# A change to a kernel

A Trainium2 kernel in raw Bass. Each change is traced through the code before it is run; then its result is given, and at the end why.

## The inputs

From the reference program:

~~~python
kernel_name = 'mk_xattn_seq_d4_seqx_r4_88f8f2'
~~~

The reference program's inputs, by name, type and shape:

~~~text
x: float32 [32, 128, 1024]
ctx_4096: float32 [32, 128, 1024]
mask_Bx1x4096_ff1: float32 [32, 1, 1024]
L0_xattn_W_in: float32 [384, 128]
L0_xattn_b_in: float32 [384]
L0_xattn_W_out: float32 [128, 128]
L0_xattn_b_out: float32 [128]
L1_xattn_Wq: float32 [1024, 1024]
L1_xattn_Aq: float32 [1024, 16]
L1_xattn_Bq: float32 [16, 1024]
L1_xattn_Wk: float32 [1024, 256]
L1_xattn_Ak: float32 [1024, 16]
L1_xattn_Bk: float32 [16, 256]
L1_xattn_Wv: float32 [1024, 256]
L1_xattn_Av: float32 [1024, 16]
L1_xattn_Bv: float32 [16, 256]
L1_xattn_Wo: float32 [1024, 1024]
L1_xattn_Ao: float32 [1024, 16]
L1_xattn_Bo: float32 [16, 1024]
L2_xattn_W_in: float32 [384, 128]
L2_xattn_b_in: float32 [384]
L2_xattn_W_out: float32 [128, 128]
L2_xattn_b_out: float32 [128]
L3_xattn_W1: float32 [6, 6]
L3_xattn_g1: float32 [6]
L3_xattn_b1: float32 [6]
L3_xattn_W2: float32 [3, 6]
L3_xattn_g2: float32 [3]
L3_xattn_b2: float32 [3]
L3_xattn_W3: float32 [1, 3]
L3_xattn_g3: float32 [1]
L3_xattn_b3: float32 [1]
~~~

## The kernel

This version passes the check below. Parts that the changes do not touch are left out, as marked.

~~~python
import numpy as np
import concourse.bass as bass
from concourse import mybir
from contextlib import ExitStack
B, C, T = 32, 128, 1024
H0, CHUNK = 8, 64
D0 = C // H0
NH, NKV = 32, 8
HD = T // NH
R = 16
LORA = 32.0 / 16.0
KNN = 30
EPS = 1e-5
NEG = -1.0e9
TINY = 1e-20
P = 128
NT = T // P
KC = T // P
# ... lines 19 to 32 stand in the diff
            return stack.enter_context(nc.sbuf_tensor(name, shape, dt))
        def sem(name):
# ... lines 35 to 43 stand in the diff
        Wk = arena[:, o:o + KC * 256].rearrange("p (k n) -> p k n", k=KC); o += KC * 256
# ... lines 45 to 52 stand in the diff
        V2flat = reg[:, 2 * T:4 * T].rearrange("p (c e d) -> p c e d", e=2, d=D0)
        hT = reg[:, 2 * T:3 * T].rearrange("p (k n) -> p k n", k=KC)
        V1 = reg[:, 3 * T:3 * T + 256]
        kexp = sb("kexp", [P, 2048])
        OT = sb("OT", [P, T])
        ctxT = sb("ctxT", [P, NT, P])
        S = [sb(f"S{n}", [P, T]) for n in range(2)]
        ET = sb("ET", [P, T])
        rel = OT[:, 0:3 * PAIRS].rearrange("p (a n) -> p a n", a=3)
        tmp = [w[:, 2 * PAIRS * n:2 * PAIRS * (n + 1)].rearrange("p (a n) -> p a n", a=2)
               for w, n in ((S[0], 0), (S[0], 1), (S[1], 0), (S[1], 1), (X1, 0))]
        pd = [sb(f"pd{n}", [P, T]) for n in range(2)]
        gbuf = [sb(f"gbuf{n}", [P, KNN, ROW]) for n in range(2)]
        mb = sb("mb", [P, 512])
        maskT = sb("maskT", [P, T])
        m8 = sb("m8", [P, 8 * ROUNDS])
        idx = sb("idx", [P, NT, 8 * ROUNDS], u32)
        idxp = sb("idxp", [P, 2, NT, KNN], u32)
        crd = sb("crd", [P, NT, KNN, 4])
        own = sb("own", [P, NT, 4])
        sph = sb("sph", [P, 3, PAIRS])
        WL = [sb(f"WL{n}", [P, 4 * P]) for n in range(2)]
        bL = sb("bL", [P, 2, 4])
        bqs = sb("bqs", [P, 2])
        bof = sb("bof", [P, 2])
        con = sb("con", [P, consts.shape[1]])
# ... lines 79 to 84 left out
        eps = con[:, 270:271]
        ones_row = con[0:1, 271:399]
        mean_w = con[:, 399:527]
        xxcol = sb("xxcol", [P, NT])
        mx = sb("mx", [P, 16])
        sm = sb("sm", [P, 16])
        bst = sb("bst", [P, 2, 6])
# ... lines 92 to 98 stand in the diff
        loraB = gbuf[1][0:R, :, :].rearrange("p a b -> p (a b)")[:, 1024:3584]
        def pb(name, n):
            return stack.enter_context(nc.psum_tensor(name, [P, 512 * n], f32))
        SC = [pb("SCA", 2), pb("SCB", 2)]
        TP = pb("TP", 2)
        PD = pb("PD", 1)
        MISC = pb("MISC", 1)
        w_ld, lora_ps, lora_done, bo_ps, prep_done = (sem(n) for n in (
            "w_ld", "lora_ps", "lora_done", "bo_ps", "prep_done"))
        ctx_ld, x_ld, mask_ld, x3_st, table_st, sph_st = (sem(n) for n in (
            "ctx_ld", "x_ld", "mask_ld", "x3_st", "table_st", "sph_st"))
        rows_in = [sem(f"rows_in{n}") for n in range(2)]
        rows_st = [sem(f"rows_st{n}") for n in range(2)]
        ctxT_ready, xx_ready, pd_ready, q_ready, k_ready, v_ready, v1_ready, hT_ready = (sem(n) for n in (
            "ctxT_ready", "xx_ready", "pd_ready", "q_ready", "k_ready", "v_ready", "v1_ready", "hT_ready"))
        scores_ready, probsT_ready, av_ready, oproj_ready, x3T_ready = (sem(n) for n in (
            "scores_ready", "probsT_ready", "av_ready", "oproj_ready", "x3T_ready"))
        sq_done, xx_evac, ctxT_evac, pd_evac, q_evac, k_evac, v1_evac, hT_evac = (sem(n) for n in (
            "sq_done", "xx_evac", "ctxT_evac", "pd_evac", "q_evac", "k_evac", "v1_evac", "hT_evac"))
        kexp_done, exp_done, et_evac, ot_evac, std_done, tab_done, sqrt_done, atan_done = (sem(n) for n in (
            "kexp_done", "exp_done", "et_evac", "ot_evac", "std_done", "tab_done", "sqrt_done", "atan_done"))
        dve_step, v2_evac, front_done, probs_done, topk_done, oproj_used, xl_done, var_done = (sem(n) for n in (
            "dve_step", "v2_evac", "front_done", "probs_done", "topk_done", "oproj_used", "xl_done", "var_done"))
# ... lines 122 to 155 stand in the diff
            A(tmp[0][:, :, :], tmp[0][:, :, :], ACT.Sqrt).then_inc(sqrt_done, 1)
            act.wait_ge(atan_in, i + 1)
            A(tmp[2][:, :, :], tmp[2][:, :, :], ACT.Arctan).then_inc(atan_done, 1)
        ROUNDS_AT = (1, 1, 1, 1, 1, 1, 1, 1, 0, 1, 1, 0)
        DIST_AT = {0: (2, 0), 1: (2, 1), 4: (4, 1), 5: (5, 0), 6: (5, 1), 7: (6, 0), 8: (7, 1)}
        NORMS_AT = {9: 0, 10: 1, 11: 2}
        BLK = stack.enter_context(nc.Block())
        waited = sem("waited")
        def settle(eng):
            eng.sem_inc(waited, 1)
        WCHUNKS = [(W, kc, w) for W, w in ((Wq, T), (Wk, NKV * HD), (Wv, NKV * HD), (Wo, T)) for kc in range(KC)]
# ... lines 167 to 171 left out
        def _(sp):
            for W, d in ((Wq, wq), (Wk, wk), (Wv, wv), (Wo, wo)):
                sp.dma_start(W, d.rearrange("(k p) n -> p k n", p=P)).then_inc(w_ld, 16)
            for n in range(4):
                sp.dma_start((loraA[:, 1024 * n:1024 * n + 1024] if n < 3 else loraO), at[n, :, :]).then_inc(w_ld, 16)
            for (lo, hi), d in (((0, 1024), bq), ((1024, 1280), bk), ((1280, 1536), bv), ((1536, 2560), bo)):
                sp.dma_start(loraB[:, lo:hi], d).then_inc(w_ld, 16)
            for n in range(2):
                sp.dma_start(WL[n][:, 0:384], w_in[n, :, :]).then_inc(w_ld, 16)
            sp.dma_start(WL[0][:, 384:512], w_out[0, :, :]).then_inc(w_ld, 16)
            sp.dma_start(WL[1][:, 384:512], w_out[1, :, :]).then_inc(w_ld, 16)
            sp.dma_start(bL[:, :, :], b_qkv).then_inc(w_ld, 16)
# ... lines 184 to 207 stand in the diff
                        sp.wait_ge(agg_ready, i * NT + NBUF)
                        sp.dma_start(X0[:, :], x3_dram[i, :, :]).then_inc(x3_ld, 16)
                    sp.wait_ge(agg_ready, i * NT + t + 1)
                    sp.dma_start(rbuf[t % NBUF].rearrange("p k r -> p (k r)"),
                                 rows_dram[t][i, :, :]).then_inc(rows_ld[t % NBUF], 16)
            sp.wait_ge(out_st, 16 * (NB + 1))
        @BLK.gpsimd
        def _(pool):
            nc.gpsimd.memset(crd[:, :, :, :], 0.0).then_inc(crd_done, 1)
            for n in range(2):
                pool.sem_inc(rows_st[n], 16)
            pool.wait_ge(prep_done, 1)
            nc.gpsimd.memset(gbuf[1][:, :, C:ROW], 0.0).then_inc(crd_done, 1)
            pool.wait_ge(crd_done, 2)
            pool.sem_inc(crd_done, NT)
            with pool.Fori(0, NB // 2) as pair:
                for odd in range(2):
# ... lines 225 to 227 left out
                    for t in range(NT):
# ... lines 229 to 231 left out
                        settle(pool)
                        for k in range(KNN):
                            nc.gpsimd.indirect_dma_start(
                                gbuf[n][:, k, :], None, table[odd],
                                bass.IndirectOffsetOnAxis(ap=idxp[:, odd, t, k:k + 1], axis=0)).then_inc(rows_in[n], 16)
                            if k == COPY_AFTER:
                                if t == 0:
                                    pool.wait_ge(rows_st[1], i * (16 * NT // 2) + 16)
                                else:
                                    pool.wait_ge(rows_in[1 - n], i * (NT // 2 * KNN * 16) + (t + 1) // 2 * KNN * 16)
# ... lines 242 to 244 left out
                                nc.gpsimd.tensor_copy(crd[:, (t - 1) % NT, :, :],
                                                      gbuf[1 - n][:, :, C:ROW]).then_inc(crd_done, 1)
            pool.wait_ge(rows_in[1], NB * NT // 2 * KNN * 16)
            settle(pool)
            nc.gpsimd.tensor_copy(crd[:, NT - 1, :, :], gbuf[1][:, :, C:ROW]).then_inc(crd_done, 1)
        @BLK.tensor
        def _(pe):
            mm = nc.tensor.matmul
# ... lines 253 to 264 left out
            def norms(b, part):
# ... lines 266 to 275 left out
            def distance(b, t, h):
# ... lines 277 to 281 left out
                mm(PD[:, :], ones_row, xxrow[0:1, h * 512:(h + 1) * 512], start=False, stop=True).then_inc(pd_ready, 1)
# ... lines 283 to 286 left out
            with pe.Fori(0, NB) as i:
                def groups(l, scores, values):
# ... lines 289 to 393 left out
                def scores1(g):
                    score_bank(1, g)
                    for b in range(2):
                        c = 2 * g + b
                        last = mm(SC[g % 2][:, b * 512:(b + 1) * 512], q_sb[:, c * P:(c + 1) * P],
                                  kexp[:, (c // 4) * 512:(c // 4 + 1) * 512], start=True, stop=True)
                    last.then_inc(scores_ready, 1)
                def values1(g):
                    for b in range(2):
                        c = 2 * g + b
                        for j in range(4):
                            h = c // 4 * 4 + j
                            last = mm(MISC[32 * j:32 * j + 32, b * P:(b + 1) * P], V1[:, h * HD:(h + 1) * HD],
                                      ET[:, b * 512 + j * P:b * 512 + (j + 1) * P], start=True, stop=True)
                    last.then_inc(av_ready, 1)
                groups(1, scores1, values1)
                for h in range(2):
                    for c in range(KC):
                        last = mm(SC[0][:, h * 512:(h + 1) * 512], OT[:, c * P:(c + 1) * P],
                                  Wo[:, c, h * 512:(h + 1) * 512], start=(c == 0), stop=(c == KC - 1))
                last.then_inc(oproj_ready, 1)
                chunk_attention(2)
                for h in range(2):
                    distance(i + 1, 0, h)
                pe.wait_ge(xl_done, i * 3 + 3)
                for t in range(NT):
# ... lines 420 to 429 stand in the diff
                    pe.wait_ge(weighted, i * NT + t + 1)
                    pe.wait_ge(agg_used, i * NT + t + 1)
                    for k in range(KNN - FOLD):
                        mm(SC[t % 2][:, 0:P], rbuf[t % NBUF][:, k, 0:C], ident, start=(k == 0), stop=False)
                    if t == 0:
                        pe.wait_ge(x3_ld, i * 16 + 16)
                    mm(SC[t % 2][:, 0:P], ident, X0[:, t * P:(t + 1) * P], start=False, stop=True)\
                        .then_inc(agg_ready, 1)
        @BLK.scalar
        def _(act):
            A = nc.scalar.activation
            act.sem_inc(x3_st, 16)
            act.sem_inc(table_st, 16)
            act.wait_ge(w_ld, N_WLD)
            for n in range(2):
                A(bqs[:, n:n + 1], bL[:, n, 0:1], ACT.Copy, scale=0.25)
            act.dma_start(ctx[:, :], ctx_in[0, :, :]).then_inc(ctx_ld, 16)
            def norms(b, part):
                act.wait_ge(xx_ready, b * 3 + part + 1)
                if part < 2:
                    A(xxrow[0:1, part * 512:(part + 1) * 512], PD[0:1, :], ACT.Copy).then_inc(xx_evac, 1)
                else:
                    A(xxcol[:, :], PD[:, 0:NT], ACT.Copy).then_inc(xx_evac, 1)
                    act.wait_ge(xx_evac, b * 3 + 3)
            def distance(b, t, h):
# ... lines 455 to 457 left out
                A(pd[t % 2][:, h * 512:(h + 1) * 512], PD[:, :], ACT.Identity,
                  bias=xxcol[:, t:t + 1], scale=2.0).then_inc(pd_evac, 1)
            act.wait_ge(ctx_ld, 16)
            A(X0[:, :], ctx[:, :], ACT.Square).then_inc(sq_done, 1)
# ... lines 462 to 465 left out
            with act.Fori(0, NB // 2) as pair:
                for odd in range(2):
                    i = pair * 2 + odd
                    def groups(l, expand, scale):
                        for g in range(4):
# ... lines 471 to 476 left out
                            A(S[g % 2][:, :], S[g % 2][:, :], ACT.Exp, scale=scale).then_inc(exp_done, 1)
                            if n in DIST_AT:
                                distance(i, *DIST_AT[n])
                            if n == 8:
                                act.dma_start(ctx[:, :], ctx_in[(i + 1) % NB, :, :]).then_inc(ctx_ld, 16)
                            if n == 9:
                                act.wait_ge(ctx_ld, i * 16 + 32)
                                act.wait_ge(pd_evac, i * 16 + 16)
                                A(X0[:, :], ctx[:, :], ACT.Square).then_inc(sq_done, 1)
# ... lines 486 to 488 left out
                            A(ET[:, :], TP[:, :], ACT.Copy).then_inc(et_evac, 1)
                            act.wait_ge(av_ready, i * 12 + n + 1)
                            A(OT[:, g * 256:(g + 1) * 256], MISC[:, 0:256], ACT.Copy).then_inc(ot_evac, 1)
                    def chunk_attention(l):
                        b = l // 2
                        act.wait_ge(k_ready, i * 3 + l + 1)
                        A(kT, SC[1][:, :], ACT.Identity, bias=bL[:, b, 1:2]).then_inc(k_evac, 1)
                        distance(i, *((6, 1) if l else (1, 0)))
                        act.wait_ge(k_evac, i * 3 + l + 1)
                        def expand(g):
                            for h in range(H0):
                                last = A(kexp[:, h * 256:(h + 1) * 256], kT[:, g * 256:(g + 1) * 256], ACT.Copy,
                                         scale=headmask[:, h:h + 1])
                            last.then_inc(kexp_done, 1)
                        expand(0)
                        for half in range(2):
# ... lines 505 to 510 left out
                            if half == 0:
                                act.wait_ge(q_ready, i * 3 + l + 1)
                                A(q_sb, SC[0][:, :], ACT.Identity, bias=bqs[:, b:b + 1], scale=0.25).then_inc(q_evac, 1)
                        distance(i, *((7, 0) if l else (1, 1)))
                        if l == 0:
                            act.wait_ge(x3_st, i * 16 + 16)
                            act.dma_start(X0[:, :], x_in[i, :, :]).then_inc(x_ld, 16)
                            act.wait_ge(ctxT_ready, i + 1)
                            act.wait_ge(own_saved, i + 1)
                            A(ctxT[:, :, :].rearrange("p t c -> p (t c)"), TP[:, :], ACT.Copy).then_inc(ctxT_evac, 1)
# ... lines 521 to 527 left out
                        A(std[:, :], mv[:, 1:2], ACT.Sqrt, bias=eps).then_inc(std_done, 1)
                    mrow = mask_in[i, :, :]
                    halves = mrow.rearrange("a (c h k) -> a c h k", h=2, k=CHUNK)
                    for h in range(2):
                        act.dma_start(mb[64 * h:64 * h + 64, :].rearrange("p (c k) -> p c k", k=CHUNK),
                                      halves[0, :, h, :].partition_broadcast(64)).then_inc(mask_ld, 16)
                    act.dma_start(maskT[:, :], mrow[0, :].partition_broadcast(P)).then_inc(mask_ld, 16)
                    chunk_attention(0)
                    act.wait_ge(k_ready, i * 3 + 2)
                    halves = kexp.rearrange("p (c j t) -> p c j t", c=4, j=4)[:, 0:2, :, :]
                    for j in range(4):
                        last = A(halves[:, :, j, :], SC[1][:, 0:256].rearrange("p (c t) -> p c t", c=2), ACT.Copy,
                                 scale=quadmask[:, j:j + 1])
                    last.then_inc(k_evac, 1)
                    act.wait_ge(v1_ready, i + 1)
                    A(V1, MISC[:, 0:256], ACT.Copy).then_inc(v1_evac, 1)
                    distance(i, 3, 1)
                    act.wait_ge(hT_ready, i + 1)
                    A(hT.rearrange("p k n -> p (k n)"), TP[:, :], ACT.Copy).then_inc(hT_evac, 1)
                    act.wait_ge(q_ready, i * 3 + 2)
                    A(q_sb, SC[0][:, :], ACT.Copy).then_inc(q_evac, 1)
                    distance(i, 4, 0)
                    act.wait_ge(k_evac, i * 3 + 2)
                    def expand1(g):
                        act.sem_inc(kexp_done, 1)
                    expand1(0)
                    groups(1, expand1, float(HD) ** -0.5)
# ... lines 555 to 557 left out
                    act.dma_start(x3_dram[i, :, :], X0[:, :]).then_inc(x3_st, 16)
                    act.wait_ge(table_st, i * 16 + 16)
                    act.wait_ge(x3T_ready, i + 1)
                    A(tab[:, :, 0:C], TP[:, :].rearrange("p (t c) -> p t c", t=NT), ACT.Copy).then_inc(tab_done, 1)
                    A(tab[:, :, C:ROW], ctxT[:, :, 0:4], ACT.Copy).then_inc(tab_done, 1)
                    act.wait_ge(tab_done, i * 2 + 2)
# ... lines 564 to 600 stand in the diff
                act.wait_ge(out_st, i * 16 + 16)
                for t in range(NT):
                    act.wait_ge(agg_ready, i * NT + t + 1 + NBUF)
                    A(X1[:, t * P:(t + 1) * P], SC[t % 2][:, 0:P], ACT.Copy).then_inc(agg_used, 1)
                act.wait_ge(agg_used, i * NT + NT + 2)
                act.dma_start(out[i, :, :], X1[:, :]).then_inc(out_st, 16)
        @BLK.vector
        def _(dve):
            V = nc.vector
            dve.sem_inc(sph_done, 1)
# ... lines 611 to 613 left out
            for n, (W, kc, w) in enumerate(WCHUNKS):
                dve.wait_ge(lora_ps, n + 1)
                V.scalar_tensor_tensor(W[:, kc, :], SC[n % 2][:, 0:w], LORA, W[:, kc, :],
                                       ALU.mult, ALU.add).then_inc(lora_done, 1)
            dve.wait_ge(lora_done, len(WCHUNKS))
            dve.wait_ge(bo_ps, 1)
            V.tensor_tensor(bof[:, :], MISC[:, 0:2], bL[:, :, 3], ALU.add).then_inc(prep_done, 1)
            dve.wait_ge(prep_done, 1)
            def relative(i):
                dve.wait_ge(crd_done, i * NT + 3)
                for c in range(3):
                    last = V.tensor_tensor(rel[:, c, :].rearrange("p (t k) -> p t k", t=NT), crd[:, :, :, c],
                                           own[:, :, c].unsqueeze(2).broadcast_to([P, NT, KNN]), ALU.subtract)
# ... lines 627 to 630 left out
            def spherical(i, step):
# ... lines 632 to 639 left out
                dve.wait_ge(sph_st, i * 16 + 16)
# ... lines 641 to 651 left out
                V.tensor_tensor(num[:, :, :], num[:, :, :], r_xy[:, :, :], ALU.mult).then_inc(atan_in, 1)
# ... lines 653 to 667 left out
                dve.sem_inc(sph_done, 1)
            dve.sem_inc(sph_st, 16)
            with dve.Fori(0, NB) as i:
                chain = [0]
                def step(ins):
                    chain[0] += 1
                    ins.then_inc(dve_step, 1)
                    dve.wait_ge(dve_step, i * DVE_STEPS + chain[0])
# ... lines 676 to 691 left out
                def groups(l, front, keys):
                    for g in range(4):
# ... lines 694 to 703 left out
                        rows = T // keys
# ... lines 705 to 709 left out
                def chunk_attention(l, x_res, y):
                    b = l // 2
                    def front(g, s):
                        rows = s[:, :].rearrange("p (b h k) -> p b h k", b=2, h=H0)
                        bias = mb[:, g * 128:(g + 1) * 128].rearrange("p (b k) -> p b k", b=2)
# ... lines 715 to 726 left out
                    if l:
                        dve.wait_ge(topk_done, i * NT + NT)
                        V.tensor_copy(idxp[:, i % 2, :, :], idx[:, :, 0:KNN]).then_inc(idxp_done, 1)
# ... lines 730 to 740 left out
                    V.bn_aggr(mv[:, :], bst[:, :, :].rearrange("p a b -> p (a b)")).then_inc(var_done, 1)
# ... lines 742 to 754 left out
                def front1(g, s):
                    sc = SC[g % 2][:, :].rearrange("p (r k) -> p r k", k=P)
                    step(V.reduce_max(mx[:, 0:8], sc, AX.X))
                    V.tensor_tensor(s[:, :].rearrange("p (r k) -> p r k", k=P), sc,
                                    mx[:, 0:8].unsqueeze(2).broadcast_to([P, 8, P]), ALU.subtract)\
                        .then_inc(front_done, 1)
                groups(1, front1, P)
# ... lines 762 to 764 left out
                V.tensor_tensor(X1[:, :], SC[0][:, :], X1[:, :], ALU.add).then_inc(xl_done, 1)
                dve.wait_ge(xl_done, i * 3 + 2)
                dve.sem_inc(oproj_used, 1)
                for _ in range(4):
                    search_round()
                chunk_attention(2, X1, X0)
# ... lines 771 to 773 left out
            def step_tail(ins):
                tail[0] += 1
                ins.then_inc(dve_step, 1)
                dve.wait_ge(dve_step, NB * DVE_STEPS + tail[0])
            relative(NB)
            spherical(NB, step_tail)
# ... lines 780 to 883 stand in the diff
                    V.tensor_tensor(b[:, 0:FOLD, 0:C], b[:, 0:FOLD, 0:C], b[:, KNN - FOLD:KNN, 0:C],
                                    ALU.add).then_inc(weighted, 1)
def constants():
    p = np.arange(P)
    c = np.zeros((P, 528), np.float32)
    c[:, 0:128] = np.eye(P)
    c[:, 128:256] = (p[:, None] // 64) == (p[None, :] // D0) % 2
    c[:, 256:264] = (p[:, None] // D0) == np.arange(H0)[None, :]
    c[:, 264:268] = (p[:, None] // HD) == np.arange(4)[None, :]
    c[:, 268] = -0.5
    c[:, 269] = -1.0
    c[:, 270] = EPS
# ... lines 896 to 901 stand in the diff
    heads = np.arange(T).reshape(2, 4, NH // NKV, HD).transpose(0, 2, 1, 3).reshape(-1)
    bias = np.stack([np.concatenate([g(f"L{l}_xattn_b_in").reshape(3, C), g(f"L{l}_xattn_b_out").reshape(1, C)])
                     for l in (0, 2)])
    return {
        "x": t(g("x")), "ctx": t(g("ctx_4096")), "mask": t(g("mask_Bx1x4096_ff1")),
        "w_in": t(np.stack([g(f"L{l}_xattn_W_in").T for l in (0, 2)])),
        "b_qkv": t(bias.transpose(2, 0, 1)),
        "w_out": t(np.stack([g(f"L{l}_xattn_W_out").T for l in (0, 2)])),
# ... lines 910 to 916 stand in the diff
    import concourse.bacc as bacc
    from concourse.bass_utils import run_bass_kernel_spmd
    nc = bacc.Bacc("TRN2", target_bir_lowering=False, num_devices=1)
    arrays = layout(inputs)
    aps = [nc.dram_tensor(f"in_{n}", a.shape, mybir.dt.from_np(a.dtype), kind="ExternalInput").ap()
           for n, a in arrays.items()]
    out = nc.dram_tensor("out", (B, C, T), mybir.dt.float32, kind="ExternalOutput").ap()
# ... lines 924 to 926 left out
~~~

## The check

Each version is built for the chip and then run in the instruction-level simulator with its race detector on. The run must end, and the outputs must be finite and agree with the reference within bounds. A version can fail by a data race, a semaphore race, a deadlock, NaN or inf, wrong values, a read of memory that it has not written, or a refusal by the build. The simulator fills memory that was never written with NaN and refuses most reads of bytes that still belong to an earlier tile.

## Change 1, to the kernel above

~~~diff
--- before.py
+++ after.py
@@ -19,14 +19,21 @@
 ROW = C + 4
 ROUNDS = 4
 PAIRS = NT * KNN
+PIECES, PW = 5, PAIRS // 5
 FOLD = 7
 COPY_AFTER = 8
 DVE_STEPS = 125
 def program(nc, x_in, ctx_in, mask_in, w_in, b_qkv, w_out, wq, wk, wv, wo, at, bq, bk, bv, bo,
-            mlp_w, consts, out, NB=B):
+            mlp_k, consts, out, NB=B):
     f32, u32 = mybir.dt.float32, mybir.dt.uint32
     ALU, ACT, AX = mybir.AluOpType, mybir.ActivationFunctionType, mybir.AxisListType
     TOTAL = NB * PAIRS
+    BATCHES = NB // min(8, NB)
+    G = PIECES * NB // BATCHES
+    GR = 3 * G
+    COLS = BATCHES * P * PW
+    CW = 512
+    NCH = COLS // CW
     stack = ExitStack()
     with stack:
         def sb(name, shape, dt=f32):
@@ -35,9 +42,10 @@
             return stack.enter_context(nc.semaphore(name))
         table = [nc.dram_tensor(f"gather_table{n}", [T, ROW], f32).ap() for n in range(2)]
         x3_dram = nc.dram_tensor("x3_scratch", [NB, P, T], f32).ap()
-        sph_dram = nc.dram_tensor("sph_scratch", [NB + 2, P, 3, PAIRS], f32).ap()
+        sph_dram = nc.dram_tensor("sph_scratch", [3, PIECES, NB, P, PW], f32).ap()
+        h3_dram = nc.dram_tensor("logit_scratch", [PIECES, NB, P, PW], f32).ap()
         rows_dram = [nc.dram_tensor(f"neighbour_rows{t}", [NB, P, KNN * ROW], f32).ap() for t in range(NT)]
-        arena = sb("arena", [P, 3 * B * PAIRS])
+        arena = sb("arena", [P, 3 * B * PAIRS + 2 * T])
         o = 0
         Wq = arena[:, o:o + KC * T].rearrange("p (k n) -> p k n", k=KC); o += KC * T
         Wo = arena[:, o:o + KC * T].rearrange("p (k n) -> p k n", k=KC); o += KC * T
@@ -45,8 +53,9 @@
         Wv = arena[:, o:o + KC * 256].rearrange("p (k n) -> p k n", k=KC); o += KC * 256
         tab = arena[:, o:o + NT * ROW].rearrange("p (t r) -> p t r", t=NT); o += NT * ROW
         xxrow = arena[:, o:o + T]; o += T
-        ctx = sb("ctx", [P, T])
-        X0 = sb("X0", [P, T])
+        o = 3 * B * PAIRS
+        ctx = arena[:, o:o + T]
+        X0 = arena[:, o + T:o + 2 * T]
         X1 = sb("X1", [P, T])
         reg = sb("reg", [P, 4 * T])
         q_sb, kT, V2 = reg[:, 0:T], reg[:, T:2 * T], reg[:, 2 * T:4 * T].rearrange("p (c n) -> p c n", c=16)
@@ -92,7 +101,7 @@
         mv = sb("mv", [P, 2])
         std = sb("std", [P, 1])
         rstd = sb("rstd", [P, 1])
-        small = sb("small", [P, 180])
+        small = sb("small", [P, 20])
         att_mx = X1[:, 0:NB * NT]
         loraA = gbuf[0][0:R, :, :].rearrange("p a b -> p (a b)")[:, 0:3072]
         loraO = gbuf[1][0:R, :, :].rearrange("p a b -> p (a b)")[:, 0:1024]
@@ -122,34 +131,33 @@
         idxp_done, own_saved, rel_done, sq_in, atan_in, sph_done, crd_done = (sem(n) for n in (
             "idxp_done", "own_saved", "rel_done", "sq_in", "atan_in", "sph_done", "crd_done"))
         rows_ld = [sem(f"rows_ld{n}") for n in range(4)]
-        mlp_ld, lin_done, h_used, stat_in, stat_ps, tstd_done, coef_done, att_in, att_exp, att_done = (sem(n) for n in (
-            "mlp_ld", "lin_done", "h_used", "stat_in", "stat_ps", "tstd_done", "coef_done", "att_in", "att_exp", "att_done"))
+        mlp_ld, stat_in, stat_ps, tstd_done, coef_done, h3_st, att_ld, att_lin, att_in, att_exp, att_done = (sem(n) for n in (
+            "mlp_ld", "stat_in", "stat_ps", "tstd_done", "coef_done", "h3_st", "att_ld", "att_lin", "att_in", "att_exp",
+            "att_done"))
+        l1_ready, l1_seen, h1_lin, h1_done, l2_ready, h2_done, a2_lin, a2_done, l3_ready, l3_seen, h3_done = (
+            sem(n) for n in ("l1_ready", "l1_seen", "h1_lin", "h1_done", "l2_ready", "h2_done", "a2_lin", "a2_done",
+                             "l3_ready", "l3_seen", "h3_done"))
         x3_ld, products, weighted, agg_ready, agg_used, out_st = (sem(n) for n in (
             "x3_ld", "products", "weighted", "agg_ready", "agg_used", "out_st"))
-        CW = min(960, TOTAL)
-        NCH = TOTAL // CW
-        SUB = CW // 2
-        chan = [arena[:, c * TOTAL:(c + 1) * TOTAL] for c in range(3)]
-        hid = [gbuf[j // 4][:, :, :].rearrange("p k r -> p (k r)")[:, (j % 4) * CW:(j % 4 + 1) * CW] for j in range(6)]
-        hstat = reg[:, 0:6 * 6 * 2 * NCH].rearrange("p (j n) -> p j n", j=6)
-        free = arena[:, TOTAL:3 * TOTAL] if NB == B else arena[:, 3 * TOTAL:3 * TOTAL + 2 * KNN * ROW]
+        chan = lambda rows, n, width: arena[0:rows, bass.ds(n * width, width)]
+        hstat = reg[:, 0:2 * 6 * NCH].rearrange("p (j n) -> p j n", j=2)
+        MK = kexp[:, 0:mlp_k.shape[1]]
+        o = 0
+        k1 = MK[0:GR, o:o + 5 * 2 * GR].rearrange("p (a n) -> p a n", a=5); o += 5 * 2 * GR
+        k2 = MK[0:GR, o:o + 2 * GR].rearrange("p (h n) -> p h n", h=2); o += 2 * GR
+        k3 = MK[0:GR, o:o + G]; o += G
+        group_mean = MK[0:GR, o:o + GR]; o += GR
+        all_mean = MK[0:G, o:o + P]; o += P
+        g1, b1, g2, b2, g3, b3 = (MK[:, o + a:o + b] for a, b in ((0, 2), (2, 4), (4, 5), (5, 6), (6, 7), (7, 8)))
+        L1w = ET[0:GR, 0:2 * GR]
+        att = arena[:, 0:TOTAL]
+        free = arena[:, B * PAIRS:B * PAIRS + 2 * KNN * ROW]
         NBUF = 4
         rbuf = [gbuf[0][:, :, :], gbuf[1][:, :, :]] + [
             free[:, n * KNN * ROW:(n + 1) * KNN * ROW].rearrange("p (k r) -> p k r", k=KNN) for n in range(2)]
-        w1, g1, b1 = small[:, 0:36].rearrange("p (j f) -> p j f", j=6), small[:, 36:42], small[:, 42:48]
-        w2, g2, b2 = small[:, 48:66], small[:, 66:69], small[:, 69:72]
-        w3, g3, b3 = small[:, 72:75], small[:, 75:76], small[:, 76:77]
-        weff = small[:, 80:98]
-        wnorm = small[:, 98:116]
-        wsum = small[:, 116:122]
-        hmv = small[:, 124:136].rearrange("p (j s) -> p j s", j=6)
-        stat = small[:, 136:142]
-        mean = small[:, 142:148]
-        tstd = small[:, 148:154]
-        gain = small[:, 154:160]
-        shift = small[:, 160:166]
-        zero = small[:, 166:167]
-        dev = small[:, 168:174]
+        hmv = small[:, 0:4].rearrange("p (j s) -> p j s", j=2)
+        stat, mean, tstd, dev = (small[:, o:o + 2] for o in (4, 6, 8, 10))
+        gain, shift = small[:, 12:16], small[:, 16:20]
         def spherical_act(act, i):
             A = nc.scalar.activation
             act.wait_ge(sq_in, i + 1)
@@ -184,24 +192,32 @@
             sp.dma_start(con[:, :], consts).then_inc(w_ld, 16)
             with sp.Fori(0, NB) as i:
                 sp.wait_ge(sph_done, i + 2)
-                sp.dma_start(sph_dram[i, :, :, :], sph[:, :, :]).then_inc(sph_st, 16)
+                sp.dma_start(sph_dram[:, :, (i + NB - 2) % NB, :, :].rearrange("c f p w -> p (c f) w"),
+                             sph[:, :, :].rearrange("p c (f w) -> p (c f) w", w=PW)).then_inc(sph_st, 16)
                 for t in range(NT):
                     sp.wait_ge(rows_in[t % 2], i * (NT // 2 * KNN * 16) + (t // 2 + 1) * KNN * 16)
                     sp.dma_start(rows_dram[t][i, :, :],
                                  gbuf[t % 2][:, :, :].rearrange("p k r -> p (k r)")).then_inc(rows_st[t % 2], 16)
             for b in (NB, NB + 1):
                 sp.wait_ge(sph_done, b + 2)
-                sp.dma_start(sph_dram[b, :, :, :], sph[:, :, :]).then_inc(sph_st, 16)
+                sp.dma_start(sph_dram[:, :, b - 2, :, :].rearrange("c f p w -> p (c f) w"),
+                             sph[:, :, :].rearrange("p c (f w) -> p (c f) w", w=PW)).then_inc(sph_st, 16)
             for n in range(2):
                 sp.wait_ge(rows_st[n], 16 * NB * NT // 2 + 16)
             sp.wait_ge(sph_st, 16 * (NB + 3))
             sp.wait_ge(x3_st, 16 * (NB + 1))
             sp.wait_ge(table_st, 16 * (NB + 1))
-            for c in range(3):
-                sp.dma_start(chan[c].rearrange("p (b n) -> p b n", b=NB),
-                             sph_dram[2:NB + 2, :, c, :].rearrange("b p n -> p b n")).then_inc(mlp_ld, 16)
-            sp.dma_start(small[:, 0:mlp_w.shape[0]], mlp_w.partition_broadcast(P)).then_inc(mlp_ld, 16)
-            sp.wait_ge(att_done, 1)
+            sp.dma_start(MK, mlp_k).then_inc(mlp_ld, 16)
+            pairs = sph_dram.rearrange("c f (g b) p w -> (c f g) (b p w)", b=BATCHES)
+            for q in range(4):
+                cols = slice(q * COLS // 4, (q + 1) * COLS // 4)
+                sp.dma_start(arena[0:GR, cols], pairs[:, cols]).then_inc(mlp_ld, 16)
+            sp.wait_ge(h3_done, NCH // 2 + 2)
+            sp.dma_start(h3_dram.rearrange("f (g b) p w -> (f g) (b p w)", b=BATCHES), arena[0:G, 0:COLS]).then_inc(h3_st, 16)
+            sp.wait_ge(h3_st, 16)
+            for f in range(PIECES):
+                sp.dma_start(att.rearrange("p (b f w) -> p b f w", f=PIECES, w=PW)[:, :, f, :],
+                             h3_dram[f, :, :, :].rearrange("b p w -> p b w")).then_inc(att_ld, 16)
             with sp.Fori(0, NB) as i:
                 for t in range(NT):
                     if t == NBUF - 1:
@@ -420,10 +436,58 @@
                     last = nc.tensor.transpose(TP[:, t * P:(t + 1) * P], X0[:, t * P:(t + 1) * P], ident)
                 last.then_inc(x3T_ready, 1)
             pe.wait_ge(pd_evac, NB * 16 + 2)
-            for n in range(6):
-                pe.wait_ge(stat_in, n + 1)
-                w = 6 if n < 2 else 3 if n < 4 else 1
-                mm(PD[:, 0:w], mean_w, stat[:, 0:w], start=True, stop=True).then_inc(stat_ps, 1)
+            def first_layer(n, u):
+                for h in range(2):
+                    last = mm(SC[u][0:GR, h * CW:(h + 1) * CW], L1w[:, h * GR:(h + 1) * GR], chan(GR, n, CW),
+                              start=True, stop=True)
+                last.then_inc(l1_ready, 1)
+            def second_layer(n, u):
+                pe.wait_ge(h1_done, n + 1)
+                pe.wait_ge(h2_done, n + 1)
+                for h in range(2):
+                    last = mm(TP[0:GR, u * CW:(u + 1) * CW], k2[:, h, :], S[u][0:GR, h * CW:(h + 1) * CW],
+                              start=(h == 0), stop=(h == 1))
+                last.then_inc(l2_ready, 1)
+            def norm_sums(l):
+                for n in range(2):
+                    pe.wait_ge(stat_in, 2 * l + n + 1)
+                    if l < 2:
+                        w = 2 - l
+                        mm(PD[0:GR, 0:w], group_mean, stat[0:GR, 0:w], start=True, stop=True).then_inc(stat_ps, 1)
+                    else:
+                        mm(PD[:, 0:1], all_mean, stat[0:G, 0:1], start=True, stop=True).then_inc(stat_ps, 1)
+            pe.sem_inc(l2_ready, 2)
+            pe.sem_inc(l3_ready, 2)
+            pe.wait_ge(coef_done, 1)
+            pe.wait_ge(mlp_ld, 80)
+            with pe.Fori(0, NCH // 2) as i:
+                for u in range(2):
+                    pe.wait_ge(l1_seen, i * 2 + u + 1)
+                    first_layer(i * 2 + u, u)
+            norm_sums(0)
+            pe.wait_ge(coef_done, 2)
+            first_layer(0, 0)
+            with pe.Fori(0, NCH // 2 - 1) as i:
+                for u in range(2):
+                    n = i * 2 + u
+                    pe.wait_ge(h1_lin, n + 2)
+                    first_layer(n + 1, 1 - u)
+                    second_layer(n, u)
+            pe.wait_ge(h1_lin, NCH)
+            first_layer(NCH - 1, 1)
+            second_layer(NCH - 2, 0)
+            second_layer(NCH - 1, 1)
+            norm_sums(1)
+            with pe.Fori(0, NCH // 4) as i:
+                for u in range(2):
+                    n = i * 2 + u
+                    pe.wait_ge(a2_done, n + 1)
+                    pe.wait_ge(h3_done, n + 1)
+                    for h in range(2):
+                        last = mm(SC[u][0:G, h * CW:(h + 1) * CW], k3, S[u][0:GR, h * CW:(h + 1) * CW],
+                                  start=True, stop=True)
+                    last.then_inc(l3_ready, 1)
+            norm_sums(2)
             pe.sem_inc(agg_ready, NBUF)
             with pe.Fori(0, NB) as i:
                 for t in range(NT):
@@ -564,37 +628,48 @@
                     act.dma_start(table[odd].rearrange("(t p) r -> p t r", p=P), tab).then_inc(table_st, 16)
             spherical_act(act, NB)
             spherical_act(act, NB + 1)
-            act.wait_ge(mlp_ld, 64)
-            n = 0
-            act.wait_ge(coef_done, 1)
-            for p in range(2):
-                if p:
-                    act.wait_ge(stat_ps, 2)
-                    A(tstd[:, 0:6], PD[:, 0:6], ACT.Sqrt, bias=eps).then_inc(tstd_done, 1)
-                    act.wait_ge(coef_done, 2)
-                for c in range(NCH):
-                    for j in range(6):
-                        if n >= 6:
-                            act.wait_ge(h_used, n - 5)
-                        w = weff if p == 0 else wnorm
-                        A(hid[j], chan[0][:, c * CW:(c + 1) * CW], ACT.Identity, scale=w[:, 3 * j:3 * j + 1],
-                          bias=(zero if p == 0 else shift[:, j:j + 1])).then_inc(lin_done, 1)
-                        n += 1
-            act.wait_ge(stat_ps, 4)
-            A(tstd[:, 0:3], PD[:, 0:3], ACT.Sqrt, bias=eps).then_inc(tstd_done, 1)
-            act.wait_ge(coef_done, 3)
-            for c in range(NCH):
-                for m in range(3):
-                    act.wait_ge(h_used, n - (5 if c == 0 else 2))
-                    A(hid[m], chan[m][:, c * CW:(c + 1) * CW], ACT.Identity, scale=gain[:, m:m + 1],
-                      bias=shift[:, m:m + 1]).then_inc(lin_done, 1)
-                    n += 1
-            act.wait_ge(stat_ps, 6)
-            A(tstd[:, 0:1], PD[:, 0:1], ACT.Sqrt, bias=eps).then_inc(tstd_done, 1)
-            act.wait_ge(coef_done, 4)
-            A(chan[1], chan[0], ACT.Identity, scale=gain[:, 0:1], bias=shift[:, 0:1]).then_inc(lin_done, 1)
-            act.wait_ge(att_in, 1)
-            A(chan[0], chan[0], ACT.Exp).then_inc(att_exp, 1)
+            act.sem_inc(h1_lin, 2)
+            act.sem_inc(h3_done, 2)
+            def norm_root(l, rows):
+                act.wait_ge(stat_ps, 2 * l + 2)
+                w = 2 if l == 0 else 1
+                A(tstd[0:rows, 0:w], PD[0:rows, 0:w], ACT.Sqrt, bias=eps[0:rows, :]).then_inc(tstd_done, 1)
+                act.wait_ge(coef_done, l + 2)
+            norm_root(0, GR)
+            with act.Fori(0, NCH // 2) as i:
+                for u in range(2):
+                    n = i * 2 + u
+                    act.wait_ge(l1_ready, n + NCH + 1)
+                    act.wait_ge(l2_ready, n + 1)
+                    for h in range(2):
+                        last = A(S[u][0:GR, h * CW:(h + 1) * CW], SC[u][0:GR, h * CW:(h + 1) * CW], ACT.Identity,
+                                 scale=gain[0:GR, h:h + 1], bias=shift[0:GR, h:h + 1])
+                    last.then_inc(h1_lin, 1)
+            norm_root(1, GR)
+            def second_norm(n, u):
+                act.wait_ge(l3_ready, n + 1)
+                A(S[u][0:GR, :], chan(GR, n, 2 * CW), ACT.Identity,
+                  scale=gain[0:GR, 2:3], bias=shift[0:GR, 2:3]).then_inc(a2_lin, 1)
+            def logits(n, u):
+                act.wait_ge(l3_ready, n + 3)
+                A(chan(G, n, 2 * CW), SC[u][0:G, :], ACT.Copy).then_inc(h3_done, 1)
+            second_norm(0, 0)
+            with act.Fori(0, NCH // 4 - 1) as i:
+                for u in range(2):
+                    second_norm(i * 2 + u + 1, 1 - u)
+                    logits(i * 2 + u, u)
+            second_norm(NCH // 2 - 1, 1)
+            logits(NCH // 2 - 2, 0)
+            logits(NCH // 2 - 1, 1)
+            norm_root(2, P)
+            act.wait_ge(att_ld, 16 * PIECES)
+            for q in range(4):
+                part = att[:, q * TOTAL // 4:(q + 1) * TOTAL // 4]
+                A(part, part, ACT.Identity, scale=gain[:, 3:4], bias=shift[:, 3:4]).then_inc(att_lin, 1)
+            for q in range(4):
+                part = att[:, q * TOTAL // 4:(q + 1) * TOTAL // 4]
+                act.wait_ge(att_in, q + 1)
+                A(part, part, ACT.Exp).then_inc(att_exp, 1)
             act.sem_inc(agg_used, 2)
             act.sem_inc(out_st, 16)
             with act.Fori(0, NB) as i:
@@ -780,104 +855,104 @@
             relative(NB + 1)
             spherical(NB + 1, step_tail)
             step = step_tail
-            dve.wait_ge(mlp_ld, 64)
-            step(V.reduce_sum(wsum, w1[:, :, 3:6], AX.X))
-            step(V.tensor_scalar(wsum, wsum, -1.0 / 3.0, None, ALU.mult))
-            we = weff.rearrange("p (j f) -> p j f", j=6)
-            step(V.tensor_tensor(we, w1[:, :, 0:3], w1[:, :, 3:6], ALU.add))
-            V.memset(zero, 0.0)
-            step(V.tensor_tensor(we, we, wsum.unsqueeze(2).broadcast_to([P, 6, 3]), ALU.add))
+            dve.sem_inc(l1_seen, 2)
+            dve.sem_inc(h2_done, 2)
+            dve.wait_ge(mlp_ld, 80)
+            V.tensor_tensor(L1w, k1[:, 0, :], k1[:, 1, :], ALU.add)
+            step(V.tensor_tensor(k1[:, 2, :], k1[:, 2, :], k1[:, 3, :], ALU.add))
+            step(V.tensor_tensor(k1[:, 2, :], k1[:, 2, :], k1[:, 4, :], ALU.add))
+            step(V.scalar_tensor_tensor(L1w, k1[:, 2, :], -1.0 / 3.0, L1w, ALU.mult, ALU.add))
             dve.sem_inc(coef_done, 1)
-            norms = [0]
-            def batch_norm(width, g, b):
+            def batch_norm(l, rows, out_rows, g, b):
+                w, o = ((2, 0), (1, 2), (1, 3))[l]
                 settle(dve)
-                for j in range(width):
-                    last = V.bn_aggr(hmv[:, j, :], hstat[:, j, :])
+                for j in range(w):
+                    last = V.bn_aggr(hmv[0:rows, j, :], hstat[0:rows, j, :])
                 step(last)
-                step(V.tensor_copy(stat[:, 0:width], hmv[:, 0:width, 0]))
+                step(V.tensor_copy(stat[0:rows, 0:w], hmv[0:rows, 0:w, 0]))
                 dve.sem_inc(stat_in, 1)
-                dve.wait_ge(stat_ps, 2 * norms[0] + 1)
-                step(V.tensor_copy(mean[:, 0:width], PD[:, 0:width]))
-                step(V.tensor_tensor(dev[:, 0:width], hmv[:, 0:width, 0], mean[:, 0:width], ALU.subtract))
-                step(V.tensor_tensor(dev[:, 0:width], dev[:, 0:width], dev[:, 0:width], ALU.mult))
-                step(V.tensor_tensor(stat[:, 0:width], dev[:, 0:width], hmv[:, 0:width, 1], ALU.add))
+                dve.wait_ge(stat_ps, 2 * l + 1)
+                step(V.tensor_copy(mean[0:out_rows, 0:w], PD[0:out_rows, 0:w]))
+                step(V.tensor_tensor(dev[0:rows, 0:w], hmv[0:rows, 0:w, 0], mean[0:rows, 0:w], ALU.subtract))
+                step(V.tensor_tensor(dev[0:rows, 0:w], dev[0:rows, 0:w], dev[0:rows, 0:w], ALU.mult))
+                step(V.tensor_tensor(stat[0:rows, 0:w], dev[0:rows, 0:w], hmv[0:rows, 0:w, 1], ALU.add))
                 dve.sem_inc(stat_in, 1)
-                norms[0] += 1
-                dve.wait_ge(tstd_done, norms[0])
-                step(V.reciprocal(gain[:, 0:width], tstd[:, 0:width]))
-                step(V.tensor_tensor(gain[:, 0:width], gain[:, 0:width], g, ALU.mult))
-                step(V.tensor_tensor(dev[:, 0:width], gain[:, 0:width], mean[:, 0:width], ALU.mult))
-                step(V.tensor_tensor(shift[:, 0:width], b, dev[:, 0:width], ALU.subtract))
-            n = 0
-            for p in range(2):
-                w = weff if p == 0 else wnorm
-                for c in range(NCH):
-                    cols = slice(c * CW, (c + 1) * CW)
-                    for j in range(6):
-                        dve.wait_ge(lin_done, n + 1)
-                        n += 1
-                        for f in (1, 2):
-                            step(V.scalar_tensor_tensor(hid[j], chan[f][:, cols], w[:, 3 * j + f:3 * j + f + 1], hid[j],
-                                                        ALU.mult, ALU.add))
-                        if p == 0:
-                            for h in range(2):
-                                last = V.bn_stats(hstat[:, j, (2 * c + h) * 6:(2 * c + h + 1) * 6],
-                                                  hid[j][:, h * SUB:(h + 1) * SUB])
-                            last.then_inc(h_used, 1)
-                        else:
-                            step(V.scalar_tensor_tensor(hid[j], hid[j], 0.2, hid[j], ALU.mult, ALU.max))
-                    if p:
-                        for m in range(3):
-                            step(V.tensor_scalar(chan[m][:, cols], hid[0], w2[:, 6 * m:6 * m + 1], None, ALU.mult))
-                            for j in range(1, 6):
-                                last = V.scalar_tensor_tensor(chan[m][:, cols], hid[j], w2[:, 6 * m + j:6 * m + j + 1],
-                                                              chan[m][:, cols], ALU.mult, ALU.add)
-                                step(last)
-                        dve.sem_inc(h_used, 6)
-                        for m in range(3):
-                            for h in range(2):
-                                step(V.bn_stats(hstat[:, m, (2 * c + h) * 6:(2 * c + h + 1) * 6],
-                                                chan[m][:, c * CW + h * SUB:c * CW + (h + 1) * SUB]))
-                if p == 0:
-                    dve.wait_ge(h_used, n)
-                    batch_norm(6, g1, b1)
-                    step(V.tensor_tensor(wnorm.rearrange("p (j f) -> p j f", j=6), we,
-                                         gain.unsqueeze(2).broadcast_to([P, 6, 3]), ALU.mult))
-                else:
-                    batch_norm(3, g2, b2)
+                dve.wait_ge(tstd_done, l + 1)
+                gain_l, shift_l = gain[0:out_rows, o:o + w], shift[0:out_rows, o:o + w]
+                step(V.reciprocal(gain_l, tstd[0:out_rows, 0:w]))
+                step(V.tensor_tensor(gain_l, gain_l, g[0:out_rows, :], ALU.mult))
+                step(V.tensor_tensor(dev[0:out_rows, 0:w], gain_l, mean[0:out_rows, 0:w], ALU.mult))
+                step(V.tensor_tensor(shift_l, b[0:out_rows, :], dev[0:out_rows, 0:w], ALU.subtract))
                 dve.sem_inc(coef_done, 1)
-            for c in range(NCH):
-                cols = slice(c * CW, (c + 1) * CW)
-                for m in range(3):
-                    dve.wait_ge(lin_done, n + 1)
-                    n += 1
-                    step(V.scalar_tensor_tensor(hid[m], hid[m], 0.2, hid[m], ALU.mult, ALU.max))
-                step(V.tensor_scalar(chan[0][:, cols], hid[0], w3[:, 0:1], None, ALU.mult))
-                for m in (1, 2):
-                    step(V.scalar_tensor_tensor(chan[0][:, cols], hid[m], w3[:, m:m + 1], chan[0][:, cols],
-                                                ALU.mult, ALU.add))
-                dve.sem_inc(h_used, 3)
+            with dve.Fori(0, NCH // 2) as i:
+                for u in range(2):
+                    n = i * 2 + u
+                    dve.wait_ge(l1_ready, n + 1)
+                    settle(dve)
+                    for h in range(2):
+                        last = V.bn_stats(hstat[0:GR, h, bass.ds(n * 6, 6)], SC[u][0:GR, h * CW:(h + 1) * CW])
+                    last.then_inc(l1_seen, 1)
+            dve.wait_ge(l1_seen, NCH + 2)
+            batch_norm(0, GR, GR, g1, b1)
+            def leaky(n, u, lin, done):
+                s = S[u][0:GR, :]
+                dve.wait_ge(lin, n)
+                V.scalar_tensor_tensor(s, s, 0.2, s, ALU.mult, ALU.max).then_inc(done, 1)
+            def second_stats(n, u):
+                dve.wait_ge(l2_ready, n + 3)
+                settle(dve)
+                V.bn_stats(hstat[0:GR, 0, bass.ds(n * 6, 6)], TP[0:GR, u * CW:(u + 1) * CW])
+                V.tensor_copy(chan(GR, n, CW), TP[0:GR, u * CW:(u + 1) * CW]).then_inc(h2_done, 1)
+            leaky(3, 0, h1_lin, h1_done)
+            with dve.Fori(0, NCH // 2 - 1) as i:
+                for u in range(2):
+                    leaky(i * 2 + u + 4, 1 - u, h1_lin, h1_done)
+                    second_stats(i * 2 + u, u)
+            leaky(NCH + 2, 1, h1_lin, h1_done)
+            second_stats(NCH - 2, 0)
+            second_stats(NCH - 1, 1)
+            dve.wait_ge(h2_done, NCH + 2)
+            batch_norm(1, GR, GR, g2, b2)
+            def third_stats(n):
+                dve.wait_ge(h3_done, n + 3)
+                settle(dve)
                 for h in range(2):
-                    step(V.bn_stats(hstat[:, 0, (2 * c + h) * 6:(2 * c + h + 1) * 6],
-                                    chan[0][:, c * CW + h * SUB:c * CW + (h + 1) * SUB]))
-            batch_norm(1, g3, b3)
-            dve.sem_inc(coef_done, 1)
-            dve.wait_ge(lin_done, n + 1)
-            step(V.scalar_tensor_tensor(chan[0], chan[1], 0.2, chan[1], ALU.mult, ALU.max))
-            a = chan[0].rearrange("p (r k) -> p r k", k=KNN)
-            over = [P, NB * NT, KNN]
-            step(V.reduce_max(att_mx, a, AX.X))
-            V.tensor_tensor(a, a, att_mx.unsqueeze(2).broadcast_to(over), ALU.subtract).then_inc(att_in, 1)
-            dve.wait_ge(att_exp, 1)
-            step(V.reduce_sum(att_mx, a, AX.X))
-            step(V.reciprocal(att_mx, att_mx))
-            V.tensor_tensor(a, a, att_mx.unsqueeze(2).broadcast_to(over), ALU.mult).then_inc(att_done, 1)
-            dve.wait_ge(att_done, 1)
+                    last = V.bn_stats(hstat[0:G, 0, bass.ds(n * 12 + h * 6, 6)], chan(G, n * 2 + h, CW))
+                last.then_inc(l3_seen, 1)
+            leaky(1, 0, a2_lin, a2_done)
+            with dve.Fori(0, NCH // 4 - 1) as i:
+                for u in range(2):
+                    leaky(i * 2 + u + 2, 1 - u, a2_lin, a2_done)
+                    third_stats(i * 2 + u)
+            leaky(NCH // 2, 1, a2_lin, a2_done)
+            third_stats(NCH // 2 - 2)
+            third_stats(NCH // 2 - 1)
+            dve.wait_ge(l3_seen, NCH // 2)
+            batch_norm(2, G, P, g3, b3)
+            rows = NB * NT // 4
+            quarters = [(att[:, q * TOTAL // 4:(q + 1) * TOTAL // 4].rearrange("p (r k) -> p r k", k=KNN),
+                         att_mx[:, q * rows:(q + 1) * rows]) for q in range(4)]
+            def shifted(q):
+                a, m = quarters[q]
+                dve.wait_ge(att_lin, q + 1)
+                step(V.scalar_tensor_tensor(a, a, 0.2, a, ALU.mult, ALU.max))
+                step(V.reduce_max(m, a, AX.X))
+                V.tensor_tensor(a, a, m.unsqueeze(2).broadcast_to([P, rows, KNN]), ALU.subtract).then_inc(att_in, 1)
+            shifted(0)
+            for q in range(4):
+                if q < 3:
+                    shifted(q + 1)
+                a, m = quarters[q]
+                dve.wait_ge(att_exp, q + 1)
+                step(V.reduce_sum(m, a, AX.X))
+                step(V.reciprocal(m, m))
+                V.tensor_tensor(a, a, m.unsqueeze(2).broadcast_to([P, rows, KNN]), ALU.mult).then_inc(att_done, 1)
+            dve.wait_ge(att_done, 4)
             with dve.Fori(0, NB) as i:
                 for t in range(NT):
                     b = rbuf[t % NBUF]
                     dve.wait_ge(rows_ld[t % NBUF], i * (NT // NBUF * 16) + (t // NBUF + 1) * 16)
-                    weights = arena[:, bass.ds(i * PAIRS + t * KNN, KNN)]
+                    weights = att[:, bass.ds(i * PAIRS + t * KNN, KNN)]
                     V.tensor_tensor(b[:, :, 0:C], b[:, :, 0:C], weights.unsqueeze(2).broadcast_to([P, KNN, C]),
                                     ALU.mult).then_inc(products, 1)
                     dve.wait_ge(products, i * NT + t + 1)
@@ -896,6 +971,25 @@
     c[:, 271:399] = 1.0
     c[:, 399:527] = 1.0 / P
     return c
+def mlp_layout(d):
+    g = lambda n: np.asarray(d[f"L3_xattn_{n}"])
+    groups = PIECES * min(8, np.asarray(d["x"]).shape[0])
+    def blocks(w):
+        k = np.zeros((w.shape[0], groups, w.shape[1], groups), w.dtype)
+        for n in range(groups):
+            k[:, n, :, n] = w
+        return k.reshape(w.shape[0] * groups, -1)
+    w1, w2, w3 = g("W1"), g("W2"), g("W3")
+    rep = lambda v: np.repeat(v, groups)[:, None]
+    parts = [blocks(w1[:, 0:3].T), blocks(w1[:, 3:6].T)]
+    parts += [blocks(np.stack([w1[:, 3 + c]] * 3)) for c in range(3)]
+    parts += [blocks(w2[:, 0:3].T), blocks(w2[:, 3:6].T), blocks(w3.T)]
+    parts += [np.repeat(np.repeat(np.eye(3, dtype=np.float32), groups, 0), groups, 1) / np.float32(groups)]
+    full = np.zeros((P, P), np.float32)
+    full[0:groups, :] = 1.0 / groups
+    parts += [full] + [rep(v) for n in ("g1", "b1") for v in (g(n)[0:3], g(n)[3:6])] + [rep(g("g2")), rep(g("b2"))]
+    parts += [np.full((P, 1), g(n)[0], np.float32) for n in ("g3", "b3")]
+    return np.concatenate([np.pad(a, ((0, P - a.shape[0]), (0, 0))) for a in parts], axis=1)
 def layout(d):
     g = lambda n: np.asarray(d[n])
     t = lambda a: np.ascontiguousarray(a)
@@ -910,7 +1004,7 @@
         "wq": t(g("L1_xattn_Wq")[:, heads]), "wk": t(g("L1_xattn_Wk")), "wv": t(g("L1_xattn_Wv")), "wo": t(g("L1_xattn_Wo")[heads]),
         "at": t(np.stack([g(f"L1_xattn_A{n}").T for n in "qkv"] + [g("L1_xattn_Ao")[heads].T])),
         "bq": t(g("L1_xattn_Bq")[:, heads]), "bk": t(g("L1_xattn_Bk")), "bv": t(g("L1_xattn_Bv")), "bo": t(g("L1_xattn_Bo")),
-        "mlp_w": t(np.concatenate([g(f"L3_xattn_{n}{l}").reshape(-1) for l in (1, 2, 3) for n in ("W", "g", "b")])),
+        "mlp_k": mlp_layout(d),
         "consts": constants(),
     }
 def kernel(**inputs):
~~~

### Trace

1. Hunks in diff order.
 - Sizes: `PIECES=5`, `PW=48`, `BATCHES=4`, `G=40`, `GR=120`, `COLS=24576`, `CW=512`, `NCH=48`; argument `mlp_w` becomes `mlp_k`.
 - DRAM: `sph_dram` is re-laid as `[3,5,32,128,48]`; `h3_dram` is new.
 - SBUF: `arena` grows by 2T, and `ctx` and `X0` become slices of it; `small` shrinks to 20.
 - Semaphores: `lin_done` and `h_used` go; the `l1_*`, `h1_*`, `l2_*`, `h2_*`, `a2_*`, `l3_*` and `h3_*` ones, `att_ld` and `att_lin` come.
 - Views: `MK` in `kexp`, `L1w` in `ET`, `hstat` in `reg`, `att` and `free` in `arena`.
 - SP: `sph` stores at a modulo index, MLP loads, the `h3_dram` round trip; the `att_done` wait is removed.
 - PE: three layers by matmul into `SC`, `TP`, and sums in `PD`.
 - ACT and DVE: the matching norm, leaky, statistics and softmax stages.
 - Host: `mlp_layout`.

2. Space. `arena` is 23040+2048 floats, exactly the old arena plus the old `ctx` and `X0`; `small` shrinks. Widths in `MK`: 1200+240+40+120+128+8 = 1736, within 2048. `hstat` takes 576 of 4096 columns. `COLS` is 24576, within 25088, so the pair load overlays `ctx` (23040 to 24063) and half of `X0` (from 24064).

3. Can that load strike `ctx`, `X0`, `kexp` or weights still in use? SP waits `table_st` at `16 * (NB + 1)`. The last table store follows ACT's wait on `x3T_ready`, incremented by PE transposes issued after `distance(i + 1, 0, h)`. The Trainium skill's TensorE page states that matmuls start and complete in program order, so PE's reads of `ctx`, `xxrow` and `kexp` are over. The last `ctx` prefetch was waited at `ctx_ld, i * 16 + 32`, and the store from `X0` is covered by `x3_st`. All those bytes are free by then.

4. `sph` stores. Trips 0 and 1 write batches 30 and 31 as throwaway data; b=32 and 33 overwrite them. Is the second write ordered? `spherical(NB)` waits `sph_st` at 33·16, meaning all 32 loop stores landed, before raising `sph_done` for b=32. The final count is 16+34·16 = 560 = `16 * (NB + 3)`. Trip 2 writes batch 0, as the old `[2:NB+2]` window did.

5. Layout. Rows `(c f g)` are 3·5·8 = 120 and columns `(b p w)` 4·128·48. `blocks` puts weight [c,j] at row (c,n), column (j,n), n in 0..39: the same row order. Columns 0..119 of `L1w` are outputs 0..2, and `g1` columns are `[0:3]`, `[3:6]`, in agreement. `k2[:, h, :]` takes inputs 3h..3h+2. `L1w` becomes W[0:3]+W[3:6]-sum/3, the old `weff`. `h3_dram` rows `(f g)` return as `p b f w`, so pair f·48+w lands at t·30+k, which `weights` slices. Host arrays are float32 with 128 rows.

6. First statistics pass. `l1_seen` starts at 2. PE at n=0 and 1 waits 1 and 2; at n=2 waits 3, which is bn_stats(0) done with `SC[0]`; at n=47 waits 48. DVE waits `l1_ready` n+1 and finally `l1_seen` 50. `SC[0]` and `SC[1]` each occupy their own two banks, so PE writing one while DVE reads the other meets no collision.

7. Norms. `stat_in` runs 1..6 and `stat_ps` 1..6. DVE waits `2 * l + 1`, ACT `2 * l + 2`; `coef_done` reaches 1 for the weights and l+2 after each norm, matching ACT's wait. PE's second product into `PD` follows DVE's stepped copy of `mean`. `group_mean` averages the 40 rows of one channel; `all_mean` broadcasts 40 rows to 128, so `PD[:, 0:1]`, `tstd`, `gain[:, 3:4]` are defined on all 128 partitions. Each row has equal counts, so averaging row means is exact.

8. Second pass. `h1_lin`, `h2_done`, `l2_ready` start at 2.
 - PE n=0: waits `h1_lin` 2, issues first_layer(1), then second_layer(0) on `h1_done` 1 and `h2_done` 1. n=1 waits 3, so lin(0) has read `SC[0]` before first_layer(2). n=45 issues first_layer(46); the tail waits 48 for lin(45), then issues 47.
 - ACT n=2 waits `l2_ready` 3: second_layer(0) has read `S[0]`.
 - DVE `leaky(3, 0)` is chunk 0; the loop does chunk n+1 then stats(n); the tail `leaky(NCH + 2, 1)` waits 50, chunk 47.
 - second_layer(2) waits `h2_done` 3, after the copy out of that `TP` bank.
 Does DVE's leaky(n+1) ahead of stats(n) form a cycle? It needs lin(n+1), which needs first_layer(n+1) and `l2_ready` n+2, only second_layer(n-1); all precede. `chan(GR, n, CW)` is overwritten only after `l2_ready` n+3, long after first_layer(n) read it.

9. Third pass, 24 chunks of 1024. ACT second_norm(2) waits `l3_ready` 3, so the product over `S[0]` is done. PE n=2 waits `h3_done` 3, logits(0) copied out of `SC[0]`. DVE third_stats(n) waits n+3. Tails: leaky(24) is chunk 23, stats 22 and 23, `l3_seen` 24. logits(n) overwrites rows 0..39 of chunk n after its second_norm read it. `hstat` index peaks at 23·12+6+6 = 288, in bounds.

10. The most delicate spot: SP waits only `h3_done` 26 (2+24) and `h3_st`, then writes `att`, columns 0..7679, while DVE may still be in third_stats. Those columns are chunks 0..7. logits(23) needs PE's product 23, hence leaky of chunk 23, which DVE issues after third_stats(21). The Trainium skill's PSUM page calls VectorE's queue strict FIFO, so the `a2_done` increment of that leaky, which PE waits for, covers the third_stats reads before it. Chunks 22 and 23, which may be pending, lie at columns 22528 and up, outside `att`. No overlap.

11. The removed `sp.wait_ge(att_done, 1)`: what protects rows loaded early? `agg_ready` rises only after `norm_sums(2)`, which needs `stat_in` 6, so all third_stats reads have finished. `rbuf[2]` and `rbuf[3]` occupy 7680..15599, clear of `att`; `X0` begins at 24064, and the reads of its bytes by the store are over once SP has passed its own `h3_st` wait, those by third_stats before `agg_ready` rises. `gbuf` no longer holds `hid`.

12. Softmax. `att_ld` 80 is the sum of five DMAs. Quarters are 64 rows of 30 = 1920. `shifted(q)` waits `att_lin`, ACT's Exp waits `att_in` q+1, DVE waits `att_exp` q+1; ACT issues all affine parts before the first Exp, so no cycle. `m` is rewritten only after the Exp that follows its subtraction. ACT's `agg_used` grant follows its last `SC` read.

13. Operands: PE reads SBUF at partition 0 and writes at most 512 fp32 per bank; DVE instructions take one PSUM input; bn_stats lengths are 512. The 40-row store has 24576 elements per row, which divide evenly into descriptors. Dynamic modulo indexing already occurs in `ctx_in[(i + 1) % NB]`. `bass.ds` with a plain integer is not otherwise visible; no printed line refuses it.

14. Forecast: no fault was found. The riskiest access is the `att` load over columns DVE scans; `pe.wait_ge(a2_done, n + 1)` before the final logits closes it. Residual doubt sits with builder details of dynamic slices. The version is expected to pass.

Verdict before the run: it passes the check (chance of passing: 82 in 100).

### Result

The version passed the check.

## Why change 1 passed

A near version failed with a data race:

~~~text
PsumBankConflict: PSUM bank conflict (core 0): DVE READ(SCA) and the earlier Activation READ(SCA) both use PSUM bank 0, partitions 0-31, and nothing orders them: the earlier instruction is Activation instruction #5010 and engine DVE is only synchronized with Activation instructions through #5009.
Prior Instruction I-3899 : ACT Activation out=[dt.float32@arena_set:R[Activation_tmp_3897][[25088, 40], [1, 1024]]] in=[dt.float32@SCA_set:[[1024, 40], [1, 1024]], 0, 1, 0] func=ActivationFunctionType.Copy  update:S[h3_done]++1
Current Instruction I-5190 : DVE BNStats out=[dt.float32@reg_set:R[DVE_tmp_5195][[4096, 40], [1, 6]]] in=[dt.float32@SCA_set:[[1024, 40], [1, 512]]] 
~~~

From that version to this one:

~~~diff
--- before.py
+++ after.py
@@ -483,5 +483,4 @@
                     n = i * 2 + u
                     pe.wait_ge(a2_done, n + 1)
-                    pe.wait_ge(l3_seen, n + 1)
                     pe.wait_ge(h3_done, n + 1)
                     for h in range(2):
@@ -859,5 +858,4 @@
             dve.sem_inc(l1_seen, 2)
             dve.sem_inc(h2_done, 2)
-            dve.sem_inc(l3_seen, 2)
             dve.wait_ge(mlp_ld, 80)
             V.tensor_tensor(L1w, k1[:, 0, :], k1[:, 1, :], ALU.add)
@@ -916,9 +914,9 @@
             dve.wait_ge(h2_done, NCH + 2)
             batch_norm(1, GR, GR, g2, b2)
-            def third_stats(n, u):
-                dve.wait_ge(l3_ready, n + 3)
+            def third_stats(n):
+                dve.wait_ge(h3_done, n + 3)
                 settle(dve)
                 for h in range(2):
-                    last = V.bn_stats(hstat[0:G, 0, bass.ds(n * 12 + h * 6, 6)], SC[u][0:G, h * CW:(h + 1) * CW])
+                    last = V.bn_stats(hstat[0:G, 0, bass.ds(n * 12 + h * 6, 6)], chan(G, n * 2 + h, CW))
                 last.then_inc(l3_seen, 1)
             leaky(1, 0, a2_lin, a2_done)
@@ -926,9 +924,9 @@
                 for u in range(2):
                     leaky(i * 2 + u + 2, 1 - u, a2_lin, a2_done)
-                    third_stats(i * 2 + u, u)
+                    third_stats(i * 2 + u)
             leaky(NCH // 2, 1, a2_lin, a2_done)
-            third_stats(NCH // 2 - 2, 0)
-            third_stats(NCH // 2 - 1, 1)
-            dve.wait_ge(l3_seen, NCH // 2 + 2)
+            third_stats(NCH // 2 - 2)
+            third_stats(NCH // 2 - 1)
+            dve.wait_ge(l3_seen, NCH // 2)
             batch_norm(2, G, P, g3, b3)
             rows = NB * NT // 4
~~~

The easiest place to break is the third layer, where both ACT and DVE need the logits that PE leaves in `SC[u]`. In the passing version only ACT reads that PSUM. `logits` copies it to `chan(G, n, 2 * CW)` and increments `h3_done`. `third_stats` waits `dve.wait_ge(h3_done, n + 3)` (the semaphore starts at 2, so copy n is complete) and runs `bn_stats` on the SBUF copy `chan(G, n * 2 + h, CW)`.

The near version waited `l3_ready, n + 3` and read `SC[u][0:G, ...]`. PE's increment released ACT's copy and DVE's statistics together, and nothing ordered the two. The message names that pair: I-3899, ACT Activation Copy from SCA updating `h3_done`, and I-5190, DVE BNStats from SCA, both on bank 0, partitions 0-31.

The rule is in the message and in the Trainium skill's PSUM page: two engines on one bank and quadrant collide, read against read included.

With DVE out of `SC`, PE's `pe.wait_ge(h3_done, n + 1)` alone guards the overwrite, so dropping its `l3_seen` wait is sound.

The trace in hindsight. The forecast was right. Step 9 decided this spot: it recounts `h3_done` 3 for PE at n=2 and n+3 for third_stats, and both hold. It never says that third_stats must stay out of `SC` while ACT copies it; bank collisions are tested only in step 6, for the first pass. Step 10 calls the `att` load the most delicate access, whereas the near run broke at the logits read. The pass settles, for the simulator, step 13's doubt about `bass.ds` with a plain integer and step 10's overlap question; chip behaviour there is not run. Step 3 quotes printed waits, but the full order of the left-out PE lines is not visible.

To carry over. When statistics are added on a matmul result that another engine evacuates, check that the two engines' PSUM reads of that bank and quadrant are ordered, or that the second engine waits for the evacuation and reads the SBUF copy.
